# Attention block over 32 area/batch pairs with split-precision score stacks: engine choice for the constant rows of the key stack

A Trainium2 kernel in raw Bass, reviewed for correctness before it was run.

## The reference

~~~python
import numpy as np
import jax
import jax.numpy as jnp
def _softmax(x, axis=-1):
    return jax.nn.softmax(x, axis=axis)
def _gelu(x):
    return jax.nn.gelu(x, approximate=True)
def _silu(x):
    return jax.nn.silu(x)
def _sigmoid(x):
    return jax.nn.sigmoid(x)
def _layernorm(x, axis=-1, eps=1e-5):
    m = jnp.mean(x, axis=axis, keepdims=True)
    v = jnp.var(x, axis=axis, keepdims=True)
    return (x - m) / jnp.sqrt(v + eps)
def _scatter_add(tgt, idx, src, axis=0):
    return tgt.at[idx].add(src)
def _segment_sum(src, seg, n):
    return jax.ops.segment_sum(src, seg, n)
kernel_name = 'mk_conv_seq_d1_conv_nchw256_9dba5c'
def setup_inputs(seed: int = 0):
    np.random.seed(seed)
    _w = jnp.asarray
    def _rec_inputs():
        import jax
        import jax.numpy as jnp
        _gk = jax.random.key(seed)
        x = 7.22e-05 + 1 * jax.random.normal(jax.random.fold_in(_gk, 1), (8, 256, 64, 64), jnp.float32)
        return x
    x = _rec_inputs()
    def _L0_conv_setup():
        import jax, jax.numpy as jnp
        import numpy as np
        B, C, H, W = (8, 256, 64, 64)
        S = 2
        A = S * S
        NH = 8
        EPS = 1e-05
        key = jax.random.key(seed)
        ks = jax.random.split(key, 4)
        scale = 0.02
        return {'x': jax.random.normal(ks[0], (B, C, H, W), jnp.float32), 'W_in': jax.random.normal(ks[1], (A, 3 * C, C), jnp.float32) * scale, 'b_in': jnp.zeros((A, 3 * C), jnp.float32), 'W_out': jax.random.normal(ks[2], (A, C, C), jnp.float32) * scale, 'b_out': jnp.zeros((A, C), jnp.float32), 'gamma': jnp.ones((C,), jnp.float32), 'beta': jnp.zeros((C,), jnp.float32)}
    _L0_conv_all = _L0_conv_setup()
    _L0_conv_in = {k: v for k, v in _L0_conv_all.items() if k in ('W_in', 'b_in', 'W_out', 'b_out', 'gamma', 'beta', )}
    del _L0_conv_all
    return {
        "x": x,
        "L0_conv_W_in": _L0_conv_in["W_in"],
        "L0_conv_b_in": _L0_conv_in["b_in"],
        "L0_conv_W_out": _L0_conv_in["W_out"],
        "L0_conv_b_out": _L0_conv_in["b_out"],
        "L0_conv_gamma": _L0_conv_in["gamma"],
        "L0_conv_beta": _L0_conv_in["beta"],
    }
def reference(x, L0_conv_W_in, L0_conv_b_in, L0_conv_W_out, L0_conv_b_out, L0_conv_gamma, L0_conv_beta):
    import jax
    import jax.numpy as jnp
    def _L0_conv_ref(x, W_in, b_in, W_out, b_out, gamma, beta):
        import jax, jax.numpy as jnp
        import numpy as np
        B, C, H, W = (8, 256, 64, 64)
        S = 2
        A = S * S
        NH = 8
        EPS = 1e-05
        b, c, h, w = x.shape
        ah, aw = (h // S, w // S)
        L = ah * aw
        dh = c // NH
        xa = x.reshape(b, c, S, ah, S, aw).transpose(0, 2, 4, 3, 5, 1).reshape(b, A, L, c)
        qkv = jnp.einsum('balc,adc->bald', xa, W_in) + b_in[None, :, None, :]
        q, k, v = jnp.split(qkv, 3, axis=-1)
        q = q.reshape(b, A, L, NH, dh)
        k = k.reshape(b, A, L, NH, dh)
        v = v.reshape(b, A, L, NH, dh)
        scale = jnp.asarray(dh, x.dtype) ** (-0.5)
        scores = jnp.einsum('balhd,bamhd->bahlm', q * scale, k)
        attn = jax.nn.softmax(scores, axis=-1)
        o = jnp.einsum('bahlm,bamhd->balhd', attn, v).reshape(b, A, L, c)
        o = jnp.einsum('balc,adc->bald', o, W_out) + b_out[None, :, None, :]
        y = o + xa
        mu = jnp.mean(y, axis=-1, keepdims=True)
        var = jnp.mean((y - mu) ** 2, axis=-1, keepdims=True)
        y = (y - mu) * jax.lax.rsqrt(var + EPS) * gamma + beta
        out = y.reshape(b, S, S, ah, aw, c).transpose(0, 5, 1, 3, 2, 4).reshape(b, c, h, w)
        return out
    def _gn(v, G=32, eps=1e-5):
        B_, C_, H_, W_ = v.shape
        g = v.reshape(B_, G, C_ // G, H_, W_)
        m = jnp.mean(g, axis=(2, 3, 4), keepdims=True)
        s = jnp.var(g, axis=(2, 3, 4), keepdims=True)
        return ((g - m) / jnp.sqrt(s + eps)).reshape(v.shape)
    def _ln_c(v, eps=1e-6):
        m = jnp.mean(v, axis=1, keepdims=True)
        s = jnp.var(v, axis=1, keepdims=True)
        return (v - m) / jnp.sqrt(s + eps)
    def _ln_t(v, eps=1e-5):
        m = jnp.mean(v, axis=-1, keepdims=True)
        s = jnp.var(v, axis=-1, keepdims=True)
        return (v - m) / jnp.sqrt(s + eps)
    def _to_tokens(v):
        B_, C_, H_, W_ = v.shape
        return v.reshape(B_, C_, H_ * W_).transpose(0, 2, 1)
    def _from_tokens(t, like):
        B_, C_, H_, W_ = like.shape
        return t.transpose(0, 2, 1).reshape(B_, C_, H_, W_)
    x = _L0_conv_ref(x, L0_conv_W_in, L0_conv_b_in, L0_conv_W_out, L0_conv_b_out, L0_conv_gamma, L0_conv_beta)
    return x
_drawn_inputs = setup_inputs
def setup_inputs(seed=0):
    import zlib
    import numpy as np
    out = dict(_drawn_inputs(seed))
    spreads = {'L0_conv_b_in': (0.0, 0.1),
     'L0_conv_b_out': (0.0, 0.1),
     'L0_conv_gamma': (1.0, 0.2),
     'L0_conv_beta': (0.0, 0.1)}
    factors = {'L0_conv_W_in': 8.0}
    for name, (base, spread) in spreads.items():
        noise = np.random.default_rng([zlib.crc32(name.encode()), seed]).standard_normal(out[name].shape)
        drawn = base * np.exp(spread * noise) if base else spread * noise
        out[name] = jnp.asarray(drawn.astype(out[name].dtype))
    for name, factor in factors.items():
        out[name] = (out[name] * factor).astype(out[name].dtype)
    return out
~~~

## The kernel before

This version failed with a data race:

~~~text
RaceCondition: Serialization hazard (Pool instruction with Q7 core 6 writing SBUF partitions 96-111 then Pool instruction with Q7 core 0 writing SBUF partitions 96-111): the earlier instruction is Pool instruction #6 and engine Pool is only synchronized with Pool instructions through #4 when the current instruction issues; two Q7 cores both reading, or both writing, the same 16 SBUF partitions at the same time can corrupt data and hang the Pool engine (seen on trn2 hardware). Make the Pool engine wait for the earlier instruction's completion before it issues the current one.
Earlier instruction:
I-597 :  PL Memset out=[dt.float32@mean_w_set:[[128, 128], [1, 128]]] mode=Const constant=998244352  update:S[const_made]++1
Current instruction:
I-598 :  PL Memset out=[dt.float32@k_stack_set+786432:[[8192, 2], [1, 8192]]] mode=Const constant=1065353216  update:S[const_made]++1
~~~

~~~python
from contextlib import ExitStack
import concourse.bass as bass
from concourse import mybir
F32 = mybir.dt.float32
F32R = mybir.dt.float32r
ALU = mybir.AluOpType
ACT = mybir.ActivationFunctionType
BATCH, CHANNELS, HEIGHT, WIDTH = 8, 256, 64, 64
SPLIT = 2
AREAS = SPLIT * SPLIT
HEADS = 8
DH = CHANNELS // HEADS
TOKENS = HEIGHT * WIDTH // AREAS
PAIRS = AREAS * BATCH
EPS = 1e-5
SCALE = float(DH) ** -0.5
P = 128
CT = CHANNELS // P
HALF = TOKENS // 2
HPS = 2
STEPS = HEADS // HPS
KEYS = TOKENS // P
SLOTS = STEPS * KEYS
LEAD = 2
GROUPS = 8
PRING = 4
QROWS = 3 * DH
CROWS = 2
ROWS = QROWS + CROWS
PIECE = 128
class Pair:
    def __init__(self, reg, off):
        self.reg, self.off = reg, off
    def at(self, n, k):
        return self.off * n + k if self.reg is None else self.reg * (2 * n) + (self.off * n + k)
    def plus(self, k):
        return Pair(self.reg, self.off + k)
    def number(self):
        return self.off if self.reg is None else self.reg * 2 + self.off
LAST, CUR, NEXT = "last", "cur", "next"
FILL = [
    (2, "rowsum", 3, LAST),
    (5, "outproj", 0, LAST), (6, "outproj", 1, LAST), (6, "maxrow", 1, CUR),
    (7, "outproj", 2, LAST), (8, "outproj", 3, LAST),
    (9, "mean", 0, LAST), (10, "rowsum", 0, CUR), (11, "mean", 1, LAST),
    (12, "var", 0, LAST), (13, "var", 1, LAST),
    (14, "qk", 0, NEXT), (14, "maxrow", 2, CUR), (15, "qk", 1, NEXT), (16, "qk", 2, NEXT),
    (17, "qk", 3, NEXT), (18, "rowsum", 1, CUR),
    (19, "v", 0, NEXT), (20, "v", 1, NEXT), (21, "v", 2, NEXT), (22, "v", 3, NEXT),
    (22, "maxrow", 3, CUR),
    (23, "qk", 4, NEXT), (24, "qk", 5, NEXT), (25, "qk", 6, NEXT), (26, "rowsum", 2, CUR),
    (27, "qk", 7, NEXT), (30, "maxrow", 0, NEXT),
]
def fills(has):
    return [f for f in FILL if f[3] in has]
class Turn:
    def __init__(self, pair, parity, has):
        self.pair, self.parity, self.has = pair, parity, has
        self.fill = fills(has)
    def filled(self, kind, index):
        n = [(k, i) for _, k, i, _ in self.fill].index((kind, index))
        first = len(fills((NEXT,)))
        second = first + len(fills((CUR, NEXT)))
        full = len(FILL)
        if self.pair.reg is None:
            p = self.pair.off
            if p < 0:
                return n
            if p == 0:
                return first + n
            if p == PAIRS:
                return second + (PAIRS - 2) * full + len(fills((LAST, CUR))) + n
        return self.pair.at(full, second - full + n)
    def whose(self, name):
        return self.pair.plus({LAST: -1, CUR: 0, NEXT: 1}[name])
def turns(engine, emit):
    emit(Turn(Pair(None, -1), 1, (NEXT,)))
    emit(Turn(Pair(None, 0), 0, (CUR, NEXT)))
    with engine.Fori(0, PAIRS // 2 - 1) as i:
        emit(Turn(Pair(i, 1), 1, (LAST, CUR, NEXT)))
        emit(Turn(Pair(i, 2), 0, (LAST, CUR, NEXT)))
    emit(Turn(Pair(None, PAIRS - 1), 1, (LAST, CUR)))
    emit(Turn(Pair(None, PAIRS), 0, (LAST,)))
def max_groups(turn, u):
    v = u + LEAD
    step, group = v // KEYS + 1, v % KEYS
    pair, whose = (turn.pair, CUR) if step < STEPS else (turn.pair.plus(1), NEXT)
    return pair, step % STEPS, group, whose in turn.has
def build(nc, x, w_in, b_qk, b_v, w_out, b_out, gamma, beta, ident_in, out):
    with ExitStack() as ctx:
        def sb(name, shape, dt=F32):
            return ctx.enter_context(nc.sbuf_tensor(name, shape, dt))
        def sem(name):
            return ctx.enter_context(nc.semaphore(name))
        q_stack = sb("q_stack", [P, STEPS, HPS, TOKENS], F32R)
        k_stack = sb("k_stack", [P, STEPS, HPS, TOKENS], F32R)
        parts = sb("parts", [P, 2, 2, TOKENS], F32R)
        x_in = sb("x_in", [P, CT, TOKENS])
        y = sb("y", [P, CT, TOKENS])
        v = sb("v", [P, 2, KEYS, CHANNELS])
        probs = sb("probs", [P, PRING, HPS * TOKENS])
        psum_of_p = sb("psum_of_p", [P, 2, HPS * TOKENS])
        attn = sb("attn", [P, CT, TOKENS])
        o_step = sb("o_step", [P, HALF])
        inv_sum = sb("inv_sum", [P, HALF])
        square = sb("square", [P, CT, HALF])
        rstd = sb("rstd", [P, TOKENS])
        wi = sb("wi", [P, CT, 3 * CHANNELS])
        bqk = sb("bqk", [P, 2 * CT])
        bv = sb("bv", [P, CHANNELS])
        wo = sb("wo", [P, CT, CHANNELS])
        bo = sb("bo", [P, CT])
        gb = sb("gb", [P, 2, CT])
        ident = sb("ident", [P, P])
        ones = sb("ones", [P, DH])
        mean_w = sb("mean_w", [P, P])
        chunk_max = sb("chunk_max", [P, HPS * KEYS, 2])
        row_max = sb("row_max", [P, HPS * KEYS])
        neg_max = sb("neg_max", [P, CROWS, HPS * KEYS], F32R)
        max_rows = sb("max_rows", [CROWS * HPS * KEYS, P], F32R)
        ps_s = ctx.enter_context(nc.psum_tensor("ps_s", [P, HPS, TOKENS], F32))
        ps_m = ctx.enter_context(nc.psum_tensor("ps_m", [P, 2, HALF], F32))
        ps_o = ctx.enter_context(nc.psum_tensor("ps_o", [P, HALF], F32))
        ps_x = ctx.enter_context(nc.psum_tensor("ps_x", [P, HALF], F32))
        const_made = sem("const_made")
        const_loaded = sem("const_loaded")
        x_loaded = sem("x_loaded")
        wo_loaded = sem("wo_loaded")
        res_loaded = sem("res_loaded")
        built = [sem(f"built{s}") for s in range(STEPS)]
        crows_loaded = sem("crows_loaded")
        o_moved = sem("o_moved")
        out_stored = sem("out_stored")
        scores_done = sem("scores_done")
        exp_done = sem("exp_done")
        pv_done = sem("pv_done")
        chunk_done = sem("chunk_done")
        chunk_maxed = sem("chunk_maxed")
        max_split = sem("max_split")
        summed = sem("summed")
        x_filled = sem("x_filled")
        x_freed = sem("x_freed")
        qk_hi = sem("qk_hi")
        o_copied = sem("o_copied")
        o_normed = sem("o_normed")
        sq_done = sem("sq_done")
        rstd_done = sem("rstd_done")
        sqrt_done = sem("sqrt_done")
        y_scaled = sem("y_scaled")
        y_final = sem("y_final")
        N_X, N_WO, N_RES, N_BUILT, N_CROWS, N_OMOVED = 64, 32, 16, 192, 64 * STEPS, 64 * STEPS
        N_S = N_E = 2 * SLOTS
        N_CHUNK = 4 * GROUPS * STEPS
        N_SPLIT, N_SUM = 3 * STEPS, (KEYS - 2) * STEPS
        block = ctx.enter_context(nc.Block())
        @block.sync
        def _(sp):
            def load_x(pair):
                n = pair.number()
                one = bass.ds(n, 1)
                area = bass.ds(n // BATCH, 1)
                sp.dma_start(x_in[:, :, :], x[one].rearrange("a t p n -> p (a t) n")).then_inc(x_loaded, 16)
                sp.dma_start(wi[:, :, :], w_in[area].rearrange("a t p n -> p (a t) n")).then_inc(x_loaded, 16)
                sp.dma_start(bqk[:, :], b_qk[area].rearrange("a p n -> (a p) n")).then_inc(x_loaded, 16)
                sp.dma_start(bv[:, :], b_v[area].partition_broadcast(P).rearrange("p a n -> p (a n)")
                             ).then_inc(x_loaded, 16)
            def build_stack(pair, step):
                for hh in range(HPS):
                    r = DH * ((step * HPS + hh) % 4)
                    for stack, qk, rows in ((q_stack, 0, (0, 0, 1)), (k_stack, 1, (0, 1, 0))):
                        for i, hilo in enumerate(rows):
                            sp.dma_start(stack[DH * i:DH * (i + 1), step, hh, :].bitcast(F32),
                                         parts[r:r + DH, qk, hilo, :].bitcast(F32)).then_inc(built[step], 16)
            def load_crows(turn, pair, step, whose):
                sp.wait_ge(x_freed, turn.filled("maxrow", step) + 1)
                for hh in range(HPS):
                    for part in range(CROWS):
                        r = (part * HPS + hh) * KEYS
                        sp.dma_start(q_stack[QROWS + part:QROWS + part + 1, step, hh, :].bitcast(F32)
                                     .rearrange("o (k n) -> o k n", k=KEYS),
                                     max_rows[r:r + KEYS, :].bitcast(F32)).then_inc(crows_loaded, 16)
            def move_o(turn, pair, step):
                sp.wait_ge(o_normed, pair.at(STEPS, step + 1))
                for hh in range(HPS):
                    r = DH * ((step * HPS + hh) % 4)
                    for lh in range(2):
                        s = DH * (2 * hh + lh)
                        sp.dma_start(attn[r:r + DH, step // 2, lh * HALF:(lh + 1) * HALF],
                                     o_step[s:s + DH, :]).then_inc(o_moved, 16)
            def load_wo(turn, pair):
                area = bass.ds((pair.number() // BATCH), 1)
                if LAST in turn.has:
                    sp.wait_ge(x_freed, turn.filled("outproj", 3) + 1)
                sp.dma_start(wo[:, :, :], w_out[area].rearrange("a t p n -> p (a t) n")).then_inc(wo_loaded, 16)
                sp.dma_start(bo[:, :], b_out[area].rearrange("a p n -> (a p) n")).then_inc(wo_loaded, 16)
            sp.dma_start(ident[:, :], ident_in).then_inc(const_loaded, 16)
            sp.dma_start(gb[:, 0, :], gamma).then_inc(const_loaded, 16)
            sp.dma_start(gb[:, 1, :], beta).then_inc(const_loaded, 16)
            load_x(Pair(None, 0))
            def emit(turn):
                p, nxt, last = turn.pair, turn.pair.plus(1), turn.pair.plus(-1)
                if CUR in turn.has:
                    if LAST in turn.has:
                        sp.wait_ge(scores_done, p.at(N_S, 0))
                    build_stack(p, 3)
                    if NEXT in turn.has:
                        load_x(nxt)
                if LAST in turn.has:
                    move_o(turn, last, 3)
                if CUR in turn.has:
                    load_crows(turn, p, 1, CUR)
                    load_wo(turn, p)
                    move_o(turn, p, 0)
                    load_crows(turn, p, 2, CUR)
                if NEXT in turn.has:
                    sp.wait_ge(x_freed, turn.filled("qk", 3) + 1)
                    for step in range(2):
                        build_stack(nxt, step)
                if LAST in turn.has:
                    n = (last.number())
                    sp.wait_ge(y_final, last.at(2 * CT, 2 * CT))
                    sp.dma_start(out[bass.ds(n, 1)].rearrange("a t p n -> p (a t) n"),
                                 y[:, :, :]).then_inc(out_stored, 16)
                if CUR in turn.has:
                    move_o(turn, p, 1)
                    load_crows(turn, p, 3, CUR)
                    n = (p.number())
                    if LAST in turn.has:
                        sp.wait_ge(out_stored, last.at(16, 16))
                    sp.dma_start(y[:, :, :], x[bass.ds(n, 1)].rearrange("a t p n -> p (a t) n")
                                 ).then_inc(res_loaded, 16)
                    move_o(turn, p, 2)
                if NEXT in turn.has:
                    sp.wait_ge(x_freed, turn.filled("qk", 7) + 1)
                    build_stack(nxt, 2)
                    load_crows(turn, nxt, 0, NEXT)
            turns(sp, emit)
            sp.wait_ge(out_stored, 16 * PAIRS)
        @block.gpsimd
        def _(pool):
            pool.memset(ones[:, :], 1.0).then_inc(const_made, 1)
            pool.memset(mean_w[:, :], 1.0 / CHANNELS).then_inc(const_made, 1)
            pool.memset(k_stack[QROWS:ROWS, :, :, :].bitcast(F32), 1.0).then_inc(const_made, 1)
            def emit(turn):
                if CUR not in turn.has:
                    return
                p = turn.pair
                for s in range(STEPS):
                    acc = psum_of_p[:, s % 2, :]
                    if s >= 2:
                        pool.wait_ge(x_freed, turn.filled("rowsum", s - 2) + 1)
                    elif LAST in turn.has:
                        pool.wait_ge(pv_done, p.at(SLOTS, 0))
                        if s == 1:
                            pool.wait_ge(x_freed, turn.filled("rowsum", 3) + 1)
                        else:
                            pool.wait_ge(x_freed, turn.filled("rowsum", 3))
                    for t in range(1, KEYS - 1):
                        u = s * KEYS + t
                        pool.wait_ge(exp_done, p.at(N_E, 2 * (u + 1)))
                        first = probs[:, (u - 1) % PRING, :] if t == 1 else acc
                        if t > 1:
                            pool.wait_ge(summed, p.at(N_SUM, s * (KEYS - 2) + t - 1))
                        pool.tensor_tensor(acc, first, probs[:, u % PRING, :], ALU.add).then_inc(summed, 1)
            turns(pool, emit)
        @block.scalar
        def _(act):
            def fill_copies(turn, u):
                for slot, kind, i, whose in turn.fill:
                    if slot != u:
                        continue
                    n = turn.filled(kind, i)
                    pair = turn.whose(whose)
                    if kind == "qk":
                        m, half = i // 2, i % 2
                        hi = parts[:, m % 2, 0, half * HALF:(half + 1) * HALF]
                        act.wait_ge(x_filled, n + 1)
                        a, b = (0, 1) if i >= 4 else (2, 3)
                        if i >= 4:
                            act.wait_ge(built[0], pair.at(N_BUILT, N_BUILT))
                            act.wait_ge(built[1], pair.at(N_BUILT, N_BUILT))
                        elif CUR in turn.has:
                            act.wait_ge(built[2], pair.at(N_BUILT, 0))
                            act.wait_ge(built[3], pair.at(N_BUILT, 0))
                        act.activation(hi, ps_x[:, :], ACT.Identity, bias=bqk[:, m:m + 1]).then_inc(qk_hi, 1)
                    elif kind == "maxrow":
                        act.wait_ge(x_filled, n + 1)
                        if not (turn.pair.reg is None and turn.pair.off < 0):
                            before = pair.at(N_CROWS, 64 * i)
                            act.wait_ge(crows_loaded, before)
                        act.activation(max_rows[:, :], ps_x[0:CROWS * HPS * KEYS, 0:P], ACT.Copy
                                       ).then_inc(x_freed, 1)
                    elif kind == "mean":
                        act.wait_ge(x_freed, n + 1)
                        if i == 1:
                            act.wait_ge(x_filled, turn.filled("var", 0) + 1)
                        for m in range(CT):
                            act.activation(square[:, m, :], y[:, m, i * HALF:(i + 1) * HALF],
                                           ACT.Square).then_inc(sq_done, 1)
            def emit(turn):
                p, last = turn.pair, turn.pair.plus(-1)
                for u in range(SLOTS):
                    if CUR in turn.has:
                        for hh in range(HPS):
                            act.wait_ge(scores_done, p.at(N_S, 2 * u + hh + 1))
                            if u >= PRING or LAST in turn.has:
                                b = u - PRING
                                bs, bt = b // KEYS, b % KEYS
                                act.wait_ge(pv_done, p.at(SLOTS, b + 1))
                                if bt == KEYS - 1:
                                    act.wait_ge(x_filled, turn.filled("rowsum", bs % STEPS) + 1)
                                else:
                                    act.wait_ge(summed, p.at(N_SUM, bs * (KEYS - 2) + max(bt, 1)))
                            act.activation(probs[:, u % PRING, hh * TOKENS:(hh + 1) * TOKENS],
                                           ps_s[:, hh, :], ACT.Exp, scale=SCALE).then_inc(exp_done, 1)
                    if u % KEYS == 0 and ((u > 0 and CUR in turn.has) or (u == 0 and LAST in turn.has)):
                        act.wait_ge(pv_done, p.at(SLOTS, u))
                        s = u // KEYS
                        if not (turn.pair.reg is None and turn.pair.off == 0 and s == 1):
                            act.wait_ge(o_moved, p.at(N_OMOVED, 64 * (s - 1)))
                        act.activation(o_step[:, :], ps_o[:, :], ACT.Copy).then_inc(o_copied, 1)
                    if LAST in turn.has and u == 15:
                        act.wait_ge(rstd_done, last.at(2, 2))
                        act.activation(rstd[:, :], rstd[:, :], ACT.Sqrt).then_inc(sqrt_done, 1)
                    if LAST in turn.has and u in (17, 18):
                        half = u - 17
                        for m in range(CT):
                            act.wait_ge(y_scaled, last.at(2 * CT, half * CT + m + 1))
                            t = y[:, m, half * HALF:(half + 1) * HALF]
                            act.activation(t, t, ACT.Identity, bias=gb[:, 1, m:m + 1],
                                           scale=gb[:, 0, m:m + 1]).then_inc(y_final, 1)
                    fill_copies(turn, u)
            act.wait_ge(const_loaded, 48)
            turns(act, emit)
        @block.vector
        def _(dve):
            def fill_copies(turn, u):
                for slot, kind, i, whose in turn.fill:
                    if slot != u:
                        continue
                    n = turn.filled(kind, i)
                    pair = turn.whose(whose)
                    if kind == "rowsum":
                        dve.wait_ge(x_filled, n + 1)
                        for c in range(0, HALF, PIECE):
                            ins = dve.reciprocal(inv_sum[:, c:c + PIECE], ps_x[:, c:c + PIECE])
                        ins.then_inc(x_freed, 1)
                        dve.wait_ge(x_freed, n + 1)
                        dve.wait_ge(o_copied, pair.at(STEPS, i + 1))
                        dve.tensor_tensor(o_step[:, :], o_step[:, :], inv_sum[:, :], ALU.mult
                                          ).then_inc(o_normed, 1)
                    elif kind == "qk":
                        m, half = i // 2, i % 2
                        hi, lo = (parts[:, m % 2, j, half * HALF:(half + 1) * HALF] for j in range(2))
                        dve.wait_ge(qk_hi, pair.at(8, i + 1))
                        dve.scalar_tensor_tensor(out=lo, in0=ps_x[:, :], scalar=bqk[:, m:m + 1],
                                                 in1=hi.bitcast(F32), op0=ALU.add, op1=ALU.subtract
                                                 ).then_inc(x_freed, 1)
                    elif kind == "v":
                        dve.wait_ge(x_filled, n + 1)
                        par = 1 - turn.parity
                        for j in range(2):
                            ins = dve.tensor_tensor(v[:, par, 2 * i + j, :], ps_x[:, j * CHANNELS:(j + 1) * CHANNELS],
                                                    bv[:, :], ALU.add)
                        ins.then_inc(x_freed, 1)
                    elif kind == "outproj":
                        half, m = i // 2, i % 2
                        dve.wait_ge(x_filled, n + 1)
                        dve.wait_ge(res_loaded, pair.at(N_RES, N_RES))
                        t = y[:, m, half * HALF:(half + 1) * HALF]
                        dve.scalar_tensor_tensor(out=t, in0=ps_x[:, :], scalar=bo[:, m:m + 1], in1=t,
                                                 op0=ALU.add, op1=ALU.add).then_inc(x_freed, 1)
                    elif kind == "mean":
                        dve.wait_ge(x_filled, n + 1)
                        for m in range(CT):
                            t = y[:, m, i * HALF:(i + 1) * HALF]
                            ins = dve.tensor_tensor(t, t, ps_x[:, :], ALU.subtract)
                        ins.then_inc(x_freed, 1)
                    elif kind == "var":
                        dve.wait_ge(x_filled, n + 1)
                        t = rstd[:, i * HALF:(i + 1) * HALF]
                        dve.tensor_scalar(t, ps_x[:, :], EPS, None, ALU.add).then_inc(x_freed, 1)
                        dve.wait_ge(x_freed, n + 1)
                        for c in range(0, HALF, PIECE):
                            ins = dve.reciprocal(t[:, c:c + PIECE], t[:, c:c + PIECE])
                        ins.then_inc(rstd_done, 1)
            def emit(turn):
                last = turn.pair.plus(-1)
                for u in range(SLOTS):
                    pair, step, group, exists = max_groups(turn, u)
                    if exists:
                        for i in range(4):
                            c = 4 * group + i
                            col = chunk_max[:, c // 2, c % 2:c % 2 + 1]
                            k = step * 4 * GROUPS + c
                            dve.wait_ge(chunk_done, pair.at(N_CHUNK, k + 1))
                            dve.tensor_reduce(col, ps_m[:, c % 2, :], mybir.AxisListType.X, ALU.max
                                              ).then_inc(chunk_maxed, 1)
                        if group == GROUPS - 1:
                            k = step * 3
                            dve.wait_ge(chunk_maxed, pair.at(N_CHUNK, (step + 1) * 4 * GROUPS))
                            dve.tensor_tensor(row_max[:, :], chunk_max[:, :, 0], chunk_max[:, :, 1],
                                              ALU.max).then_inc(max_split, 1)
                            dve.wait_ge(max_split, pair.at(N_SPLIT, k + 1))
                            if not (pair.reg is None and pair.off == 0 and step == 0):
                                dve.wait_ge(crows_loaded, pair.at(N_CROWS, 64 * step))
                            dve.tensor_scalar(neg_max[:, 0, :], row_max[:, :], -1.0, None, ALU.mult
                                              ).then_inc(max_split, 1)
                            dve.wait_ge(max_split, pair.at(N_SPLIT, k + 2))
                            dve.scalar_tensor_tensor(out=neg_max[:, 1, :], in0=row_max[:, :], scalar=-1.0,
                                                     in1=neg_max[:, 0, :].bitcast(F32), op0=ALU.mult,
                                                     op1=ALU.subtract).then_inc(max_split, 1)
                    fill_copies(turn, u)
                    if LAST in turn.has and u in (16, 17):
                        half = u - 16
                        dve.wait_ge(sqrt_done, last.at(1, 1))
                        for m in range(CT):
                            t = y[:, m, half * HALF:(half + 1) * HALF]
                            dve.tensor_tensor(t, t, rstd[:, half * HALF:(half + 1) * HALF], ALU.mult
                                              ).then_inc(y_scaled, 1)
            turns(dve, emit)
        @block.tensor
        def _(pe):
            pe.wait_ge(const_loaded, 48)
            pe.wait_ge(const_made, 3)
            def scores(turn, u, hh):
                p, s, t = turn.pair, u // KEYS, u % KEYS
                if hh == 0 and t == 0:
                    pe.wait_ge(crows_loaded, p.at(N_CROWS, 64 * (s + 1)))
                if u > 0 or LAST in turn.has:
                    pe.wait_ge(exp_done, p.at(N_E, 2 * (u - 1) + hh + 1))
                for lh in range(2):
                    ins = pe.matmul(ps_s[:, hh, lh * HALF:(lh + 1) * HALF],
                                    k_stack[0:ROWS, s, hh, t * P:(t + 1) * P],
                                    q_stack[0:ROWS, s, hh, lh * HALF:(lh + 1) * HALF], start=True, stop=True)
                ins.then_inc(scores_done, 1)
            def max_chunks(turn, u, which):
                pair, step, group, exists = max_groups(turn, u)
                if not exists:
                    return
                if group == 0 and 0 in which:
                    pe.wait_ge(built[step], pair.at(N_BUILT, N_BUILT))
                for i in which:
                    c = 4 * group + i
                    hh, lt, mh = c // (2 * KEYS), c // 2 % KEYS, c % 2
                    k = step * 4 * GROUPS + c
                    if k >= 2 or not (pair.reg is None and pair.off == 0):
                        pe.wait_ge(chunk_maxed, pair.at(N_CHUNK, k - 1))
                    pe.matmul(ps_m[:, c % 2, :], q_stack[0:QROWS, step, hh, lt * P:(lt + 1) * P],
                              k_stack[0:QROWS, step, hh, mh * HALF:(mh + 1) * HALF],
                              start=True, stop=True).then_inc(chunk_done, 1)
            def weighted(pair, parity, u):
                s, t = u // KEYS, u % KEYS
                pe.wait_ge(exp_done, pair.at(N_E, 2 * (u + 1)))
                if t == 0 and not (pair.reg is None and pair.off == 0 and s == 0):
                    pe.wait_ge(o_copied, pair.at(STEPS, s))
                for hh in range(HPS):
                    h = s * HPS + hh
                    for lh in range(2):
                        j = 2 * hh + lh
                        ins = pe.matmul(ps_o[DH * j:DH * (j + 1), :], v[:, parity, t, h * DH:(h + 1) * DH],
                                        probs[:, u % PRING, j * HALF:(j + 1) * HALF],
                                        start=(t == 0), stop=(t == KEYS - 1), tile_position=(0, DH * j))
                ins.then_inc(pv_done, 1)
            def fill(turn, kind, i, whose):
                n = turn.filled(kind, i)
                pair = turn.whose(whose)
                if not (turn.pair.reg is None and turn.pair.off < 0 and turn.fill[0][1:3] == (kind, i)):
                    pe.wait_ge(x_freed, n)
                if kind == "rowsum":
                    pe.wait_ge(summed, pair.at(N_SUM, (i + 1) * (KEYS - 2)))
                    tail = probs[:, (KEYS * (i + 1) - 1) % PRING, :]
                    for src in (psum_of_p[:, i % 2, :], tail):
                        for j in range(4):
                            ins = pe.matmul(ps_x[DH * j:DH * (j + 1), :], ones[:, :],
                                            src[:, j * HALF:(j + 1) * HALF], start=(src is not tail),
                                            stop=(src is tail), tile_position=(0, DH * j))
                elif kind == "outproj":
                    half, m = i // 2, i % 2
                    pe.wait_ge(o_moved, pair.at(N_OMOVED, N_OMOVED))
                    pe.wait_ge(wo_loaded, pair.at(N_WO, N_WO))
                    for t in range(CT):
                        ins = pe.matmul(ps_x[:, :], wo[:, t, m * P:(m + 1) * P],
                                        attn[:, t, half * HALF:(half + 1) * HALF],
                                        start=(t == 0), stop=(t == CT - 1))
                elif kind == "mean":
                    for t in range(CT):
                        ins = pe.matmul(ps_x[:, :], mean_w[:, :], y[:, t, i * HALF:(i + 1) * HALF],
                                        start=(t == 0), stop=(t == CT - 1))
                elif kind == "var":
                    pe.wait_ge(sq_done, pair.at(2 * CT, (i + 1) * CT))
                    for t in range(CT):
                        ins = pe.matmul(ps_x[:, :], mean_w[:, :], square[:, t, :],
                                        start=(t == 0), stop=(t == CT - 1))
                elif kind == "qk":
                    m, half = i // 2, i % 2
                    col = (m % 2) * CHANNELS + (m // 2) * P
                    pe.wait_ge(x_loaded, pair.at(N_X, N_X))
                    for t in range(CT):
                        ins = pe.matmul(ps_x[:, :], wi[:, t, col:col + P],
                                        x_in[:, t, half * HALF:(half + 1) * HALF],
                                        start=(t == 0), stop=(t == CT - 1))
                elif kind == "v":
                    for j in range(2):
                        kt = 2 * i + j
                        for t in range(CT):
                            ins = pe.matmul(ps_x[:, j * CHANNELS:(j + 1) * CHANNELS],
                                            x_in[:, t, kt * P:(kt + 1) * P], wi[:, t, 2 * CHANNELS:3 * CHANNELS],
                                            start=(t == 0), stop=(t == CT - 1))
                elif kind == "maxrow":
                    pe.wait_ge(max_split, pair.at(N_SPLIT, 3 * (i + 1)))
                    ins = pe.transpose(ps_x[0:CROWS * HPS * KEYS, 0:P],
                                       neg_max[:, :, :].rearrange("p a b -> p (a b)").bitcast(F32), ident[:, :])
                ins.then_inc(x_filled, 1)
            def emit(turn):
                p = turn.pair
                for u in range(SLOTS):
                    if CUR in turn.has:
                        scores(turn, u, 0)
                    max_chunks(turn, u, (0, 1))
                    if u > 0 and CUR in turn.has:
                        weighted(p, turn.parity, u - 1)
                    elif u == 0 and LAST in turn.has:
                        weighted(p.plus(-1), 1 - turn.parity, SLOTS - 1)
                    if CUR in turn.has:
                        scores(turn, u, 1)
                    max_chunks(turn, u, (2, 3))
                    for slot, kind, i, whose in turn.fill:
                        if slot == u:
                            fill(turn, kind, i, whose)
            turns(pe, emit)
_ORDER = ("x", "w_in", "b_qk", "b_v", "w_out", "b_out", "gamma", "beta", "ident")
def kernel(x, L0_conv_W_in, L0_conv_b_in, L0_conv_W_out, L0_conv_b_out, L0_conv_gamma, L0_conv_beta):
    import numpy as np
    import concourse.bacc as bacc
    from concourse.bass_utils import run_bass_kernel_spmd
    rows, cols = HEIGHT // SPLIT, WIDTH // SPLIT
    a = {}
    t = np.asarray(x).reshape(BATCH, CHANNELS, SPLIT, rows, SPLIT, cols).transpose(2, 4, 0, 1, 3, 5)
    a["x"] = t.reshape(PAIRS, CT, P, TOKENS)
    a["w_in"] = np.asarray(L0_conv_W_in).transpose(0, 2, 1).reshape(AREAS, CT, P, 3 * CHANNELS)
    b_in = np.asarray(L0_conv_b_in)
    a["b_qk"] = b_in[:, :2 * CHANNELS].reshape(AREAS, 2, CT, P).transpose(0, 3, 2, 1).reshape(AREAS, P, 2 * CT)
    a["b_v"] = b_in[:, 2 * CHANNELS:]
    a["w_out"] = np.asarray(L0_conv_W_out).transpose(0, 2, 1).reshape(AREAS, CT, P, CHANNELS)
    a["b_out"] = np.asarray(L0_conv_b_out).reshape(AREAS, CT, P).transpose(0, 2, 1)
    a["gamma"] = np.asarray(L0_conv_gamma).reshape(CT, P).T
    a["beta"] = np.asarray(L0_conv_beta).reshape(CT, P).T
    a["ident"] = np.eye(P, dtype=np.float32)
    a = {k: np.ascontiguousarray(v) for k, v in a.items()}
    nc = bacc.Bacc("TRN2", target_bir_lowering=False, num_devices=1)
    ins = [nc.dram_tensor(f"in_{k}", a[k].shape, F32, kind="ExternalInput").ap() for k in _ORDER]
    out = nc.dram_tensor("out_y", (PAIRS, CT, P, TOKENS), F32, kind="ExternalOutput").ap()
    build(nc, *ins, out)
    r = run_bass_kernel_spmd(nc, [{f"in_{k}": a[k] for k in _ORDER}], core_ids=[0])
    got = np.asarray(r.results[0]["out_y"]).reshape(SPLIT, SPLIT, BATCH, CHANNELS, rows, cols)
    return np.ascontiguousarray(got.transpose(2, 3, 0, 4, 1, 5)).reshape(BATCH, CHANNELS, HEIGHT, WIDTH)
~~~

## The change

The kernel runs area attention with output projection, residual and layer norm, software-pipelined over 32 pairs on all engines with hand-written semaphores. Scores use float32r stacks of hi/lo parts, with two extra contraction rows that subtract the row maximum. Those rows are ones in `k_stack` and the negated maximum in `q_stack`. This version fills the ones rows from the Vector engine instead of Pool, so Pool keeps only two full-height memsets and its running sums.

~~~diff
--- before.py
+++ after.py
@@ -239,9 +239,8 @@
         @block.gpsimd
         def _(pool):
             pool.memset(ones[:, :], 1.0).then_inc(const_made, 1)
             pool.memset(mean_w[:, :], 1.0 / CHANNELS).then_inc(const_made, 1)
-            pool.memset(k_stack[QROWS:ROWS, :, :, :].bitcast(F32), 1.0).then_inc(const_made, 1)
             def emit(turn):
                 if CUR not in turn.has:
                     return
                 p = turn.pair
@@ -417,8 +416,9 @@
                         for m in range(CT):
                             t = y[:, m, half * HALF:(half + 1) * HALF]
                             dve.tensor_tensor(t, t, rstd[:, half * HALF:(half + 1) * HALF], ALU.mult
                                               ).then_inc(y_scaled, 1)
+            dve.memset(k_stack[QROWS:ROWS, :, :, :].bitcast(F32), 1.0).then_inc(const_made, 1)
             turns(dve, emit)
         @block.tensor
         def _(pe):
             pe.wait_ge(const_loaded, 48)
~~~

## The check

The check is the build for the chip, then a run in the instruction-level simulator with its race detector on. The run must end, and the outputs must be finite and agree with the reference within bounds. The ways it can end:

A. it passes
B. a data race: two accesses to the same memory (SBUF, PSUM or DRAM) that nothing orders, a PSUM bank conflict among them
C. a semaphore race: a wait that different increments can meet, or an increment or clear that is not ordered with a wait and can change what the wait sees
D. deadlock or hang: instructions wait on each other for ever, whether the build finds the cycle, the simulator stops, or the run times out
E. NaN or inf turns up in an output or on the way
F. wrong values: finite, but they differ from the reference by more than the check allows
G. a read of memory that was never written or still holds another tile's data, or an access out of bounds
H. the build refuses the kernel: no space, an operand or instruction that the hardware rules do not allow, or a check of the builder such as low-precision accumulation
I. the chip stops the program with an error

## The review, before the run

**Changed lines.** `dve.memset(k_stack[QROWS:ROWS, ...])` writes partitions 96–97, 8192 fp32 each. The only other writers of `k_stack` are the `build_stack` DMAs, on partitions 0–95. The only reader of rows 96–97 is `scores`, behind `pe.wait_ge(const_made, 3)`. Pool gives 2 increments and Vector 1, so the wait equals the total and no subset can meet it. A start at 96 with two partitions is legal. The memset waits for nothing, so it cannot block.

**Pool.** `ones`, `mean_w` and every `tensor_tensor` span 128 partitions, so each Q7 core stays on its own 16. This removes the reported core 6/core 0 overlap. The chained sum waits `summed` for t>1. `psum_of_p` reuse waits for the earlier row sum: `filled("rowsum", s - 2) + 1`, or `rowsum 3` at a turn's start. For s=0 the missing +1 is right, because rowsum 3 is the turn's first fill and buffer 0 belonged to step 2.

**x_filled/x_freed.** FILL has 28 entries: 13 NEXT, 6 CUR, 9 LAST. Turn 0 starts at 13, turn 1 at 32, turn 31 at 31·28+4=872 and turn 32 at 887, all as `filled` computes. Each fill waits `x_freed >= n`, so increments from Scalar and Vector are totally ordered.

**DMA semaphores shared by successive transfers.**
- `crows_loaded`: 64 per step. The next `load_crows` follows a `maxrow` copy that waits `64 * i`, so batches never overlap.
- `o_moved`: 64 per step. The next move needs `o_normed`, then `o_copied`, which itself waits for the earlier moves.
- `built[s]`: 12 DMAs × 16 = 192, one batch per pair.
- `x_loaded` 64, `wo_loaded` 32, `res_loaded` 16 and `out_stored` 16 are each reissued only after the last consumer.

**Stack reuse.** Steps 0–1 are rebuilt after qk3 (slot 17), when scores through slot 15 are done. Step 2 is rebuilt after qk7 (slot 27). Step 3 waits `scores_done` for the whole previous pair. `parts` is guarded by `built[2]`/`built[3]` for qk0–3 and `built[0]`/`built[1]` for qk4–7.

**probs ring.** Slot b is overwritten after `pv_done` b+1 and `summed` bs·6+max(bt,1). For bt=7 it waits instead for the row sum that reads the tail. For u=0..3 with LAST, b=-4..-1 gives bs=-1, which lands on the previous pair's step 3 as intended.

**PSUM.** The tensors use 4+2+1+1 = 8 banks. `ps_s` is guarded per head by `exp_done`, `ps_m` per bank by `chunk_maxed` k-1, and `ps_o` by `o_copied`. Scalar and Vector read `ps_x` one after the other through `qk_hi`. Column tiles start in separate quadrants, so `start` clears nothing of another group. This agrees with the zero-region rule in the Trainium skill, "PSUM — Partial Sum Buffer".

**Same-engine dependences on Vector.** The reads of `chunk_max`, `row_max`, `neg_max`, `inv_sum` and `rstd` each follow a wait on the producer's increment.

**Deadlock.** The tightest spot is Scalar at slot 11, waiting for var 0 at PE slot 12. PE needs exp(11), already issued, `sq_done` 2 from slot 9, and Vector's mean 1 and `chunk_maxed` increments, which do not need Scalar. Sync's order (step 3 move, crows 1, wo, step 0 move, crows 2, builds, store, step 1 move, crows 3) matches the slot order 2, 6, 8, 10, 14, 17, 18, 18, 22. The last turn needs only LAST work.

**Layouts and numerics.** `b_qk` is ordered ct·2+qk, matching `m`. Head h goes to tile h//4, row 32·(h%4). The products hi·hi + lo·hi + hi·lo keep near-fp32 scores. The maximum is subtracted as hi plus lo, and `SCALE` is applied inside Exp. Variance plus EPS, reciprocal, then Sqrt gives rstd. All read regions are written first.

**Least trust.** The rest of the schedule: the earlier run stopped at a start-up memset, so the steady-state loop has no run behind it. The `ps_x` chain spanning Scalar, Vector, Pool and sync would be the first suspect, but its counts close.

Chances: A 74, B 9, C 4, D 4, E 1, F 4, G 1, H 2, I 1.

Forecast: A.

## The result

The version failed with a data race.

~~~text
RaceCondition: Single-core race (core 0)
WRITE(inv_sum) without proper synchronization with prior op READ(inv_sum) which is DVE instruction #6310, but this WRITE is only synchronized with DVE instructions through #6309.
Prior Instruction I-5205 : DVE TensorTensor wait:S[o_copied]>=127 out=[dt.float32@o_step_set:[[512, 128], [1, 512]]] in=[dt.float32@o_step_set:[[512, 128], [1, 512]], dt.float32@inv_sum_set:[[512, 128], [1, 512]]] op=AluOpType.mult  update:S[o_normed]++1
Current Instruction I-5207 : DVE Reciprocal wait:S[x_filled]>=888 out=[dt.float32@inv_sum_set:[[512, 128], [1, 128]]] in=[dt.float32@ps_x_set:[[512, 128], [1, 128]]] 
~~~

## The repair

A later version passed the same check. Against the failing version:

~~~diff
--- before.py
+++ after.py
@@ -340,6 +340,8 @@
                     n = turn.filled(kind, i)
                     pair = turn.whose(whose)
                     if kind == "rowsum":
+                        if not (pair.reg is None and pair.off == 0 and i == 0):
+                            dve.wait_ge(o_normed, pair.at(STEPS, i))
                         dve.wait_ge(x_filled, n + 1)
                         for c in range(0, HALF, PIECE):
                             ins = dve.reciprocal(inv_sum[:, c:c + PIECE], ps_x[:, c:c + PIECE])
~~~

## Why

The race is a write-after-read on `inv_sum` within the Vector engine. Each row sum writes `inv_sum` with four `dve.reciprocal` pieces. It then multiplies `o_step` by `inv_sum`, and the next row sum overwrites the same single buffer. The row-sum branch's only wait before that overwrite is `dve.wait_ge(x_filled, n + 1)`.

**Which two.** The prior multiply waits `o_copied` >= 127. `pair.at(STEPS, i + 1)` gives 31·4 + 3, so this is row sum 2 of pair 31, slot 26 of turn 31. The reciprocal waits `x_filled` >= 888. In turn 32, `filled` gives 32 + 30·28 + 15 + 0 = 887, so this is that turn's first fill, row sum 3 of pair 31 at slot 2.

**What the `x_filled` wait proves.** Turn 31 has no NEXT work, so row sum 2 is its last fill, with n = 872 + 14 = 886. Its `x_freed` increment, the 887th, sits on the last reciprocal piece: `ins.then_inc(x_freed, 1)`. The multiply comes after it and increments only `o_normed`. PE waits for `x_freed` >= 887 and `summed`, then raises `x_filled` to 888. Neither depends on the multiply. Vector meets no other wait in between: `max_groups` has no work late in turn 31 or in turn 32. So Vector is synchronised through the reciprocal before the multiply, which fits "only synchronized with DVE instructions through #6309".

**Why the earlier row sums were ordered.** They were ordered by a long path:
- The multiply raises `o_normed`.
- Sync's `move_o` waits for it and the DMAs raise `o_moved`.
- Scalar waits `o_moved` before the next copy into `o_step` and raises `o_copied`.
- PE waits `o_copied` in `weighted` at `t == 0`, at slots 1, 9, 17 and 25.
- PE then fills the row sum at slots 2, 10, 18 and 26 and raises `x_filled`.

For row sum 3 the link is slot 1, where `weighted(p, turn.parity, u - 1)` starts the current pair. That call is under `u > 0 and CUR in turn.has`. Turn 32 has only LAST, so the call and its wait vanish. Scalar still waits for the move at slot 0 of turn 32, but Vector's own wait on `o_copied` 128 stands after the reciprocal.

**The change under review.** The moved memset does not touch this path. The row-sum code is the same in the version before, whose run stopped at a start-up Pool memset. The Pool message did not return.

**The repair.** `dve.wait_ge(o_normed, pair.at(STEPS, i))` asks here for 31·4 + 3 = 127, which is exactly the increment of the earlier multiply. Vector therefore overwrites `inv_sum` only after the read has completed. This is a real ordering, not a silencing. It cannot block, since Vector itself gave that increment earlier in program order. The guard `if not (pair.reg is None and pair.off == 0 and i == 0)` only skips the first row sum, where nothing precedes. By the trace above the wait is redundant for all row sums but the last. It puts the order beside the buffer instead of leaving it to PE's schedule.

Moving the `o_copied` wait ahead of the reciprocals would, by the code, also close the path through `o_moved`; not run. The repaired version passed, so the check reported no further fault. Because the repair guards every row sum, its pass does not separately prove that the earlier ones were ordered; the trace and the absence of an earlier report support it.

## On a chip

Nothing shown demonstrates harm on a chip. The Trainium skill, "VectorE: DVE Perf Modes", measures stale same-engine reads after writes and says the drain is no data-visibility fence, but it reports no case of a later instruction's write overtaking an earlier instruction's read. By the code, PE must also wait for the sums of step 3 before the reciprocal can start, so the multiply would very likely be long finished; this is timing, not an ordering.

## The review in hindsight

The review forecast a pass and gave this letter 9. The step that fell short, though true as written, is "The reads of `chunk_max`, `row_max`, `neg_max`, `inv_sum` and `rstd` each follow a wait on the producer's increment." That closes write-then-read only. The opposite direction, the next row sum's reciprocal overwriting `inv_sum` before the multiply has read it, was never asked, although `inv_sum` has one copy and is refilled four times per pair.

Two lines would have shown it before any run. The `x_freed` increment hangs on the reciprocal, so it says nothing of the multiply, and `o_normed` is waited on only by sync. Following `o_normed` onward leads through `o_moved` and `o_copied` to PE's wait in `weighted`, which turn 32 does not execute: its one call of `weighted`, at slot 0, has t = 7.

"The last turn needs only LAST work" was said of deadlock and is right there, but the review did not trace that peeled turn for lost ordering. It is the turn where a wait that ordered other buffers disappears. The remark that the steady-state loop had no run behind it was sound, and so was naming the `ps_x` chain as the first suspect, but "its counts close" tests only the counts on `x_filled` and `x_freed`.

The findings on the memset, `const_made` and Pool agree with the run, which got past the earlier message.

## What to carry to other kernels

For every single-copy scratch buffer, check both directions on the same engine: the read after the write, and the next write after the last read. An increment placed on the producer does not cover a consumer that follows it. Where the order comes only through other engines, repeat the trace in the peeled first and last turns, because work that is skipped there takes its waits with it. When a version replaces one that stopped at start-up, treat all the code behind that stop as unchecked.
